# Start of both MoE layers reworked: first group loaded per tile with its norm split over two engines, later norms, PSUM clears and the x1 copy moved, width dispatch made a binary tree

A Trainium2 kernel in raw Bass, reviewed for correctness before it was run.

## The reference

~~~python
import numpy as np
import jax
import jax.numpy as jnp
def _softmax(x, axis=-1):
    return jax.nn.softmax(x, axis=axis)
def _gelu(x):
    return jax.nn.gelu(x, approximate=True)
def _silu(x):
    return jax.nn.silu(x)
def _sigmoid(x):
    return jax.nn.sigmoid(x)
def _layernorm(x, axis=-1, eps=1e-05):
    m = jnp.mean(x, axis=axis, keepdims=True)
    v = jnp.var(x, axis=axis, keepdims=True)
    return (x - m) / jnp.sqrt(v + eps)
def _scatter_add(tgt, idx, src, axis=0):
    return tgt.at[idx].add(src)
def _segment_sum(src, seg, n):
    return jax.ops.segment_sum(src, seg, n)
kernel_name = 'mk_macaron_d1_jaxref_r4_5462de'
def setup_inputs(seed: int=0):
    np.random.seed(seed)
    _w = jnp.asarray
    def _L0_attn_setup():
        import jax, jax.numpy as jnp
        import numpy as np
        from jax import lax
        B, L, D = (4, 512, 512)
        R = 512
        DH = D // 4
        key = jax.random.key(seed)
        ks = jax.random.split(key, 12)
        s = 0.02
        x = jax.random.normal(ks[0], (B, L, D), dtype=jnp.float32)
        Wu = jax.random.normal(ks[1], (R, D), dtype=jnp.float32) * s
        bu = jnp.zeros((R,), dtype=jnp.float32)
        Wv = jax.random.normal(ks[2], (R, D), dtype=jnp.float32) * s
        bv = jnp.zeros((R,), dtype=jnp.float32)
        Wg1 = jax.random.normal(ks[3], (DH, D), dtype=jnp.float32) * s
        bg1 = jnp.zeros((DH,), dtype=jnp.float32)
        Wg2 = jax.random.normal(ks[4], (R, DH), dtype=jnp.float32) * s
        bg2 = jnp.zeros((R,), dtype=jnp.float32)
        conv_w = jax.random.normal(ks[5], (D, 1, 3), dtype=jnp.float32) * s
        conv_b = jnp.zeros((D,), dtype=jnp.float32)
        return {'x': x, 'Wu': Wu, 'bu': bu, 'Wv': Wv, 'bv': bv, 'Wg1': Wg1, 'bg1': bg1, 'Wg2': Wg2, 'bg2': bg2, 'conv_w': conv_w, 'conv_b': conv_b}
    _L0_attn_in = _L0_attn_setup()
    def _L0_ffn_setup():
        import math
        import jax, jax.numpy as jnp
        import numpy as np
        NUM_EXPERTS = 8
        HIDDEN = 512
        INTER = 2048
        CAP_FACTOR = 1.25
        MIN_CAP = 4
        B, S = (4, 512)
        def _capacity(num_tokens: int, num_experts: int) -> int:
            cap = math.floor(CAP_FACTOR * num_tokens / num_experts)
            cap += cap % 2
            return max(cap, MIN_CAP)
        key = jax.random.key(seed)
        k1, k2, k3, k4 = jax.random.split(key, 4)
        std_h = math.sqrt(0.1 / HIDDEN)
        std_i = math.sqrt(0.1 / INTER)
        inputs = jax.random.normal(k1, (B, S, HIDDEN), dtype=jnp.float32)
        gate_weight = jax.random.normal(k2, (NUM_EXPERTS, HIDDEN), dtype=jnp.float32) * std_h
        wi = jax.random.normal(k3, (NUM_EXPERTS, HIDDEN, INTER), dtype=jnp.float32) * std_h
        wo = jax.random.normal(k4, (NUM_EXPERTS, INTER, HIDDEN), dtype=jnp.float32) * std_i
        return {'inputs': inputs, 'gate_weight': gate_weight, 'wi': wi, 'wo': wo}
    _L0_ffn_in = _L0_ffn_setup()
    _d = {'L0_attn_x': _L0_attn_in['x'], 'L0_attn_Wu': _L0_attn_in['Wu'], 'L0_attn_bu': _L0_attn_in['bu'], 'L0_attn_Wv': _L0_attn_in['Wv'], 'L0_attn_bv': _L0_attn_in['bv'], 'L0_attn_Wg1': _L0_attn_in['Wg1'], 'L0_attn_bg1': _L0_attn_in['bg1'], 'L0_attn_Wg2': _L0_attn_in['Wg2'], 'L0_attn_bg2': _L0_attn_in['bg2'], 'L0_attn_conv_w': _L0_attn_in['conv_w'], 'L0_attn_conv_b': _L0_attn_in['conv_b'], 'L0_ffn_gate_weight': _L0_ffn_in['gate_weight'], 'L0_ffn_wi': _L0_ffn_in['wi'], 'L0_ffn_wo': _L0_ffn_in['wo']}
    _x0 = _d['L0_attn_x']
    _d['L0_attn_x'] = jax.random.normal(jax.random.fold_in(jax.random.key(seed), 1), (2, 1024, 512), dtype=_x0.dtype)
    del _x0
    return _d
def reference(L0_attn_x, L0_attn_Wu, L0_attn_bu, L0_attn_Wv, L0_attn_bv, L0_attn_Wg1, L0_attn_bg1, L0_attn_Wg2, L0_attn_bg2, L0_attn_conv_w, L0_attn_conv_b, L0_ffn_gate_weight, L0_ffn_wi, L0_ffn_wo):
    def _L0_attn_ref(x, Wu, bu, Wv, bv, Wg1, bg1, Wg2, bg2, conv_w, conv_b):
        import jax, jax.numpy as jnp
        import numpy as np
        from jax import lax
        B, L, D = (4, 512, 512)
        R = 512
        DH = D // 4
        xc = jnp.transpose(x, (0, 2, 1))
        t = lax.conv_general_dilated(xc, conv_w, window_strides=(1,), padding=[(1, 1)], dimension_numbers=('NCH', 'OIH', 'NCH'), feature_group_count=D)
        t_out = jnp.transpose(t + conv_b[None, :, None], (0, 2, 1))
        u = jnp.einsum('bld,rd->blr', x, Wu) + bu
        v = jnp.einsum('bld,rd->blr', x, Wv) + bv
        h = jax.nn.relu(jnp.einsum('bld,hd->blh', x, Wg1) + bg1)
        gates = jax.nn.sigmoid(jnp.einsum('blh,rh->blr', h, Wg2) + bg2)
        u_gated = u * gates
        v_gated = v * gates
        k_cumsum = jnp.cumsum(u_gated, axis=1)
        global_out = k_cumsum * v_gated
        uv_term = jnp.einsum('blr,rd->bld', global_out, Wu.T[:R, :])
        return t_out + uv_term
    def _L0_ffn_ref(inputs, gate_weight, wi, wo):
        import math
        import jax, jax.numpy as jnp
        import numpy as np
        NUM_EXPERTS = 8
        HIDDEN = 512
        INTER = 2048
        CAP_FACTOR = 1.25
        MIN_CAP = 4
        B, S = (4, 512)
        def _capacity(num_tokens: int, num_experts: int) -> int:
            cap = math.floor(CAP_FACTOR * num_tokens / num_experts)
            cap += cap % 2
            return max(cap, MIN_CAP)
        b, s, h = inputs.shape
        tokens = inputs.reshape(-1, h)
        T = tokens.shape[0]
        E = gate_weight.shape[0]
        C = _capacity(T, E)
        logits = tokens.astype(jnp.float32) @ gate_weight.astype(jnp.float32).T
        probs = jax.nn.softmax(logits, axis=-1)
        top1 = jnp.argmax(logits, axis=-1)
        mask = jax.nn.one_hot(top1, E, dtype=jnp.int32)
        ranks = jnp.cumsum(mask, axis=0) - 1
        mask = mask * (ranks < C).astype(jnp.int32)
        ranks_tok = jnp.sum(mask * ranks, axis=-1)
        ranks_oh = jax.nn.one_hot(ranks_tok, C, dtype=jnp.float32)
        weight = mask.astype(probs.dtype) * probs
        combine_weights = weight[:, :, None] * ranks_oh[:, None, :]
        sec_mask = jax.lax.stop_gradient(combine_weights != 0).astype(inputs.dtype)
        dispatch = jnp.einsum('tec,th->ech', sec_mask, tokens)
        hmid = jnp.einsum('ech,ehi->eci', dispatch, wi)
        hmid = jax.nn.gelu(hmid, approximate=False)
        eout = jnp.einsum('eci,eih->ech', hmid, wo)
        out = jnp.einsum('tec,ech->th', combine_weights.astype(inputs.dtype), eout)
        return out.reshape(b, s, h)
    x = L0_attn_x
    x = x + 0.5 * _L0_ffn_ref(_layernorm(x, axis=-1), L0_ffn_gate_weight, L0_ffn_wi, L0_ffn_wo)
    x = x + _L0_attn_ref(_layernorm(x, axis=-1), L0_attn_Wu, L0_attn_bu, L0_attn_Wv, L0_attn_bv, L0_attn_Wg1, L0_attn_bg1, L0_attn_Wg2, L0_attn_bg2, L0_attn_conv_w, L0_attn_conv_b)
    x = x + 0.5 * _L0_ffn_ref(_layernorm(x, axis=-1), L0_ffn_gate_weight, L0_ffn_wi, L0_ffn_wo)
    return x
_drawn_inputs = setup_inputs
def setup_inputs(seed=0):
    import zlib
    import numpy as np
    out = dict(_drawn_inputs(seed))
    spreads = {'L0_attn_bu': (0.0, 0.1),
     'L0_attn_bv': (0.0, 0.1),
     'L0_attn_bg1': (0.0, 0.729),
     'L0_attn_bg2': (0.0, 0.1),
     'L0_attn_conv_b': (0.0, 0.1)}
    factors = {'L0_attn_conv_w': 5.368, 'L0_ffn_gate_weight': 8.0, 'L0_ffn_wi': 8.0, 'L0_ffn_wo': 8.0}
    for name, (base, spread) in spreads.items():
        noise = np.random.default_rng([zlib.crc32(name.encode()), seed]).standard_normal(out[name].shape)
        drawn = base * np.exp(spread * noise) if base else spread * noise
        out[name] = jnp.asarray(drawn.astype(out[name].dtype))
    for name, factor in factors.items():
        out[name] = (out[name] * factor).astype(out[name].dtype)
    return out
~~~

## The kernel before

This version passed the check below.

Parts that the change does not touch are left out, as marked.

~~~python
from contextlib import ExitStack
import concourse.bass as bass
from concourse import mybir
ALU = mybir.AluOpType
ACT = mybir.ActivationFunctionType
F32 = mybir.dt.float32
F32R = mybir.dt.float32r
BF16 = mybir.dt.bfloat16
I32 = mybir.dt.int32
AX_X = mybir.AxisListType.X
P = 128
BATCH, SEQ, D = 2, 1024, 512
T = BATCH * SEQ
TILES = T // P
DC = D // P
E, INTER = 8, 2048
CAP = 320
SLOTS = E * CAP
PARTS = [(0, 128), (128, 128), (256, 64)]
WIDTHS = (*range(208, CAP, 16), CAP)
GROUP = 4
GROUPS = TILES // GROUP
GT = GROUP * P
UNIT = 512
UNITS = INTER // UNIT
HALF = 256
STEPS = INTER // HALF
ICS = HALF // P
DH = D // 4
ROW = D + 4
W_COL, STD_COL, MEAN_COL, TOKEN_COL = range(D, ROW)
EPS = 1e-5
KB = 1024
GATE0, BU0, BV0, BG20, CB0, BG10, CW0, SMALL = 0, 32, 36, 40, 44, 48, 49, 64
def build_kernel(nc, x, wuT, wvT, wg1T, wg2T, small_in, wi, wo, out):
    x_tiles = x.rearrange("b (n p) d -> p (b n) d", p=P)
    out_tiles = out[0:T, :].rearrange("(n p) d -> p n d", p=P)
    disp = nc.dram_tensor("disp", [SLOTS + T, ROW], F32, kind="Internal").ap()
    x1 = nc.dram_tensor("x1", [T + SLOTS, D], F32, kind="Internal").ap()
    with ExitStack() as ctx:
# ... lines 41 to 129 left out
        acc = [ctx.enter_context(nc.psum_tensor(f"acc{k}", [P, 512], F32)) for k in range(4)]
        psH = [ctx.enter_context(nc.psum_tensor(f"psH{k}", [P, 512], F32)) for k in range(2)]
        psT = [ctx.enter_context(nc.psum_tensor(f"psT{k}", [P, 512], F32)) for k in range(2)]
        ps_logitT = [acc[k][0:E, :] for k in (0, 1)]
        ps_logit = [acc[k][:, 0:GROUP * E] for k in (0, 1)]
        ps_rank = [acc[k][:, 0:GROUP * E] for k in (2, 3)]
        def sem(name):
            return ctx.enter_context(nc.semaphore(name))
        class Layer:
            def __init__(self, n):
                self.var_done = sem(f"var_done{n}")
                self.rstd_done = sem(f"rstd_done{n}")
                self.xn_done = sem(f"xn_done{n}")
                self.cols_done = sem(f"cols_done{n}")
                self.slots_set = sem(f"slots_set{n}")
                self.xT_done = sem(f"xT_done{n}")
                self.xT_copied = sem(f"xT_copied{n}")
                self.logits_done = sem(f"logits_done{n}")
                self.lgT_copied = sem(f"lgT_copied{n}")
                self.lg_turned = sem(f"lg_turned{n}")
                self.lg_copied = sem(f"lg_copied{n}")
                self.diff_done = sem(f"diff_done{n}")
                self.exp_done = sem(f"exp_done{n}")
                self.oh_done = sem(f"oh_done{n}")
                self.before_done = sem(f"before_done{n}")
                self.rank_done = sem(f"rank_done{n}")
                self.rank_used = sem(f"rank_used{n}")
                self.taken_done = sem(f"taken_done{n}")
                self.rows_done = sem(f"rows_done{n}")
                self.scattered = sem(f"scattered{n}")
                self.wi_in = [sem(f"wi_in{n}_{k}") for k in range(2)]
                self.wo_in = [sem(f"wo_in{n}_{k}") for k in range(2)]
# ... lines 162 to 174 left out
                self.dt_hi = sem(f"dt_hi{n}")
                self.dt_lo = sem(f"dt_lo{n}")
                self.outT_done = sem(f"outT_done{n}")
                self.rows_set = sem(f"rows_set{n}")
                self.meta = sem(f"meta{n}")
                self.may_send = sem(f"may_send{n}")
                self.xr_done = sem(f"xr_done{n}")
                self.out_dve = sem(f"out_dve{n}")
                self.kept = sem(f"kept{n}")
                self.res_out = sem(f"res_out{n}")
                self.eotok_free = sem(f"eotok_free{n}")
        layers = [Layer(0), Layer(1)]
        x_in = [sem(f"x_in{k}") for k in range(GROUPS)]
        small_loaded = sem("small_loaded")
        w_raw_in = sem("w_raw_in")
        uv_hi = sem("uv_hi")
        uv_lo = sem("uv_lo")
        g_hi = sem("g_hi")
        g_lo = sem("g_lo")
        pool_const = sem("pool_const")
        dve_const = sem("dve_const")
        zero_out = sem("zero_out")
        dve_seq = sem("dve_seq")
        x1_tile = [sem(f"x1_tile{j}") for j in range(GROUP)]
        x1_in = [sem(f"x1_in{g}") for g in range(1, GROUPS)]
        n_xn0 = sem("n_xn0")
        n_var = sem("n_var")
        n_rstd = sem("n_rstd")
        n_xn = sem("n_xn")
        n_T = sem("n_T")
# ... lines 205 to 219 left out
        d_tap = sem("d_tap")
        d_conv = sem("d_conv")
        p_conv = sem("p_conv")
        d_addc = sem("d_addc")
        p_uv = sem("p_uv")
        d_addu = sem("d_addu")
        block = ctx.enter_context(nc.Block())
        HELD = [(0, psT[0]), (2, psH[1]), (1, psT[1])]
        RING = 1 + 3 * DC
        @block.sync
        def _(sp):
            sp.dma_start(small[:, :], small_in).then_inc(small_loaded, 16)
            for g in range(GROUPS):
                sp.dma_start(xt[:, g * GROUP:(g + 1) * GROUP, :],
                             x_tiles[:, g * GROUP:(g + 1) * GROUP, :]).then_inc(x_in[g], 16)
            sp.wait_ge(dve_const, 1)
            for k in range(4):
                rows = SLOTS // 4
                sp.dma_start(disp[k * rows:(k + 1) * rows, 0:TOKEN_COL].rearrange("(p r) d -> p r d", p=P),
                             zeros[:, :].rearrange("p (r d) -> p r d", d=TOKEN_COL)).then_inc(zero_out, 16)
            def load_wi(s, e, u, k):
                sp.dma_start(raw_wi[k][:, :, :],
                             wi[bass.ds(e, 1), :, u * UNIT:(u + 1) * UNIT]
                             .rearrange("a (c p) i -> p (a c) i", p=P)).then_inc(s.wi_in[k], 16)
            def load_wo(s, e, u, k):
                sp.dma_start(raw_wo[k][:, :, :],
                             wo[bass.ds(e, 1), u * UNIT:(u + 1) * UNIT, :]
                             .rearrange("a (c p) d -> p (a c) d", p=P)).then_inc(s.wo_in[k], 16)
            for n, s in enumerate(layers):
                if n == 1:
                    for g in range(GROUPS - 1):
                        sp.wait_ge(d_addu, GROUP * (g + 1))
                        q = slice(g * GROUP, (g + 1) * GROUP)
                        sp.dma_start(out_tiles[:, q, :], xt[:, q, :]).then_inc(s.kept, 16)
                    sp.wait_ge(d_addu, TILES)
                for k in range(2):
                    load_wi(s, 0, k, k)
                for k in range(2):
                    load_wo(s, 0, k, k)
                if n == 0:
                    sp.dma_start(x1[0:T, :], x.rearrange("b l d -> (b l) d")).then_inc(s.kept, 16)
                    sp.wait_ge(s.xn_done, GROUPS)
                    sp.dma_start(raw_u[0][:, :, :], wuT.rearrange("(c p) r -> p c r", p=P)).then_inc(w_raw_in, 16)
                    sp.dma_start(raw_u[1][:, :, :], wvT.rearrange("(c p) r -> p c r", p=P)).then_inc(w_raw_in, 16)
                    sp.dma_start(raw_g1[:, :, :], wg1T.rearrange("(c p) r -> p c r", p=P)).then_inc(w_raw_in, 16)
                    sp.dma_start(raw_g2[:, :], wg2T).then_inc(w_raw_in, 16)
                else:
                    q = slice((GROUPS - 1) * GROUP, TILES)
                    sp.dma_start(out_tiles[:, q, :], xt[:, q, :]).then_inc(s.kept, 16)
                def ahead(e, k, s=s):
                    done = e * STEPS + 2 * (k + 1)
                    sp.wait_ge(s.wi_lo, done)
                    load_wi(s, e + (k + 2) // UNITS, (k + 2) % UNITS, k % 2)
                    sp.wait_ge(s.wo_lo, done)
                    load_wo(s, e + (k + 2) // UNITS, (k + 2) % UNITS, k % 2)
                with sp.Fori(0, E - 1) as e:
                    for k in range(UNITS):
                        ahead(e, k)
                for k in range(UNITS - 2):
                    ahead(E - 1, k)
                if n == 0:
                    sp.wait_ge(uv_lo, 2 * DC)
                    sp.wait_ge(g_lo, 2)
                    sp.wait_ge(s.res_out, 48 * E)
                    x1_tiles = x1[0:T, :].rearrange("(n p) d -> p n d", p=P)
                    for j in range(GROUP):
                        sp.dma_start(xt[:, j, :], x1_tiles[:, j, :]).then_inc(x1_tile[j], 16)
                    for g in range(1, GROUPS):
                        q = slice(g * GROUP, (g + 1) * GROUP)
                        sp.dma_start(xt[:, q, :], x1_tiles[:, q, :]).then_inc(x1_in[g - 1], 16)
            sp.wait_ge(layers[1].res_out, 48 * E)
        @block.gpsimd
        def _(pool):
# ... lines 293 to 301 left out
            pool.iota(desc[:, :, :], [[-1, E], [0, GROUP]], base=E, channel_multiplier=0,
                      allow_small_or_imprecise_dtypes=True).then_inc(pool_const, 1)
            pool.iota(slot0[:, :, :], [[CAP, E], [0, GROUP]], base=-1, channel_multiplier=0,
                      allow_small_or_imprecise_dtypes=True).then_inc(pool_const, 1)
            pool.iota(spare[:, :], [[P, TILES]], base=SLOTS, channel_multiplier=1,
                      allow_small_or_imprecise_dtypes=True).then_inc(pool_const, 1)
            pool.iota(slot_rows[:, :], [[1, SLOTS // P]], base=T, channel_multiplier=SLOTS // P,
                      allow_small_or_imprecise_dtypes=True).then_inc(pool_const, 1)
            def power(g, var_sem, rstd_sem):
                pool.wait_ge(var_sem, g + 1)
                q = slice(g * GROUP, (g + 1) * GROUP)
                pool.tensor_tensor(rstd[:, q], var[:, q], expo[:, q], ALU.pow).then_inc(rstd_sem, 1)
                pool.wait_ge(rstd_sem, 2 * g + 1)
                pool.tensor_tensor(shift[:, q], neg_mean[:, q], rstd[:, q], ALU.mult).then_inc(rstd_sem, 1)
            def columns(g, s):
                pool.wait_ge(s.rstd_done, 2 * g + 2)
                q = slice(g * GROUP, (g + 1) * GROUP)
                pool.tensor_tensor(xn[:, q, STD_COL], var[:, q], rstd[:, q], ALU.mult).then_inc(s.cols_done, 1)
                pool.tensor_copy(xn[:, q, MEAN_COL], mv[:, q, 0]).then_inc(s.cols_done, 1)
            def scatter(g, s):
                pool.wait_ge(s.rows_done, g + 1)
                pool.wait_ge(s.xn_done, g + 1)
                pool.wait_ge(s.slots_set, 1)
                pool.wait_ge(s.rows_set, 16)
                pool.wait_ge(s.cols_done, 2 * g + 2)
                if s is layers[0] and g == 0:
                    pool.wait_ge(zero_out, 64)
                for t in range(g * GROUP, (g + 1) * GROUP):
                    pool.indirect_dma_start(disp[:, :], bass.IndirectOffsetOnAxis(ap=to_row[:, t:t + 1], axis=0),
                                            xn[:, t, :], None).then_inc(s.scattered, 16)
            def load_tokens(s, e):
                pool.dma_start(dtok[:, 0:2, :], disp[bass.ds(e * CAP, 256), :]
                               .rearrange("(c p) d -> p c d", p=P)).then_inc(s.dtok_in, 16)
                pool.dma_start(dtok[0:64, 2, :], disp[bass.ds(e * CAP + 256, 64), :]).then_inc(s.dtok_in, 16)
            def set_rows(s):
                pool.dma_start(disp[0:SLOTS, TOKEN_COL].rearrange("(p r) -> p r", p=P),
                               slot_rows[:, :], allow_slow_non_contiguous=True).then_inc(s.rows_set, 16)
            s0 = layers[0]
            for n, s in enumerate(layers):
                pool.sem_inc(s.eotok_free, 1)
                pool.iota(xn[:, :, TOKEN_COL], [[P, TILES]], base=0, channel_multiplier=1,
                          allow_small_or_imprecise_dtypes=True).then_inc(s.slots_set, 1)
                if n == 0:
# ... lines 345 to 369 left out
                pool.wait_ge(s.slots_set, 2)
                pool.wait_ge(s.scattered, 16 * TILES)
                load_tokens(s, 0)
                pool.wait_ge(s.kept, 16 if n == 0 else 16 * GROUPS)
                target = (x1, out)[n]
                def expert(e, last, s=s, target=target):
                    pool.wait_ge(s.tokT_done, DC * e + DC)
                    pool.wait_ge(s.xr_done, 3 * e + 3)
# ... lines 378 to 387 left out
                    pool.sem_inc(s.eotok_free, 1)
                with pool.Fori(0, E - 1) as e:
                    expert(e, False)
                expert(E - 1, True)
        @block.scalar
        def _(act):
            copy = ACT.Copy
            for n, s in enumerate(layers):
                act.sem_inc(s.gelu_done, ICS)
                act.sem_inc(s.eoT_done, 1)
                def norm(g, rstd_sem, xn_sem, tiles=GROUP):
                    act.wait_ge(rstd_sem, 2 * (g + 1))
                    for t in range(g * GROUP, g * GROUP + tiles):
                        ins = act.activation(xn[:, t, 0:D], xt[:, t, :], ACT.Identity,
                                             bias=shift[:, t:t + 1], scale=rstd[:, t:t + 1])
                    ins.then_inc(xn_sem, 1)
                def copy_tokens(g, s=s):
                    for c in range(DC):
                        act.wait_ge(s.xT_done, DC * g + c + 1)
                        if c == 0 and g >= 2:
                            act.wait_ge(s.logits_done, g - 1)
                        act.activation(xTt[:, g % 2, c, :], psT[c % 2][:, :], copy).then_inc(s.xT_copied, 1)
                def exps(g, s=s):
                    act.wait_ge(s.diff_done, g + 1)
                    act.activation(sel[:, g % 2], sel[:, g % 2], ACT.Exp).then_inc(s.exp_done, 1)
                if n == 0:
                    norm(0, s.rstd_done, s.xn_done)
                for g in range(GROUPS):
                    if n == 0 and g + 1 < GROUPS:
                        norm(g + 1, s.rstd_done, s.xn_done)
                    copy_tokens(g)
                    if g >= 2:
                        exps(g - 2)
                exps(GROUPS - 2)
                exps(GROUPS - 1)
                act.preload_act_table(ACT.Gelu)
                def wi_split(e, step, s=s):
                    k = (step // 2) % 2
                    if step % 2 == 0:
                        act.wait_ge(s.wi_in[k], 32 * e + 16 * (step // 4 + 1))
                    act.wait_ge(s.h_ready, ICS * STEPS * e + ICS * (step + 1))
                    act.activation(wih[:, step % 2, :, :],
                                   raw_wi[k][:, :, (step % 2) * HALF:(step % 2 + 1) * HALF],
                                   copy).then_inc(s.wi_hi, 1)
                def wo_split(e, step, s=s):
# ... lines 433 to 436 left out
                    act.activation(woh[:, step % 2, :, :],
                                   raw_wo[k][:, (step % 2) * ICS:(step % 2 + 1) * ICS, :],
                                   copy).then_inc(s.wo_hi, 1)
                def tokens(e, c, s=s):
                    act.wait_ge(s.tokT_done, DC * e + c + 1)
                    act.activation(dth[:, c, :], psT[c % 2][:, 0:CAP], copy).then_inc(s.dt_hi, 1)
                wi_split(0, 0)
                wi_split(0, 1)
                wo_split(0, 0)
                for c in range(DC):
                    tokens(0, c)
                def expert(e, last, s=s):
                    for step in range(STEPS):
                        act.wait_ge(s.ht_lo, STEPS * e + step + 1)
# ... lines 451 to 480 left out
                    for c in range(DC):
                        act.wait_ge(s.acc_done, DC * e + c + 1)
                        act.activation(eoT[:, c, :], acc[c][:, 0:CAP], copy).then_inc(s.eoT_done, 1)
                with act.Fori(0, E - 1) as e:
                    expert(e, False)
# ... lines 486 to 529 left out
                for g in range(GROUPS):
                    for c in range(DC):
                        i = DC * g + c
                        u = RING * g + 1 + 3 * c
                        if c == 3 and g + 1 < GROUPS:
                            copy_xT(g + 1)
                        act.wait_ge(p_ring, u + 1)
                        if i >= 1:
                            act.wait_ge(d_vg, i)
                        act.activation(gate[:, :], acc[u % 4][:, :], ACT.Sigmoid,
                                       bias=small[:, BG20 + c:BG20 + c + 1]).then_inc(a_gate, 1)
                        if c >= 1:
                            glob_hi(i - 1)
                        if c == 1:
                            conv_mid(g)
                        if c == 2 and g + 1 < GROUPS:
                            norm(g + 1, n_rstd, n_xn)
                    if g + 1 < GROUPS:
                        split_xT(g + 1)
                        relu(g + 1)
                    glob_hi(DC * g + DC - 1)
                    if g >= 2:
                        norm(g - 2, nxt.rstd_done, nxt.xn_done)
                for g in range(GROUPS - 2, GROUPS):
                    norm(g, nxt.rstd_done, nxt.xn_done)
        @block.vector
        def _(dve):
            seq = [0]
            def then(ins):
                ins.then_inc(dve_seq, 1)
                seq[0] += 1
            def settle():
                dve.wait_ge(dve_seq, seq[0])
            def lo(out, full, hi):
                return dve.tensor_tensor(out, full, hi.bitcast(F32), ALU.subtract)
            def moments(g, var_sem, loaded):
                q = slice(g * GROUP, (g + 1) * GROUP)
                for j in range(GROUP):
                    if loaded and (j == 0 or loaded[j] is not loaded[j - 1]):
                        dve.wait_ge(loaded[j], 16)
                    then(dve.bn_stats(stats[:, j, :], xt[:, g * GROUP + j, :]))
                settle()
                for j in range(GROUP):
                    then(dve.bn_aggr(mv[:, g * GROUP + j, :], stats[:, j, :]))
                settle()
                then(dve.tensor_scalar(neg_mean[:, q], mv[:, q, 0], -1.0, None, ALU.mult))
                settle()
                dve.tensor_scalar(var[:, q], mv[:, q, 1], EPS, None, ALU.add).then_inc(var_sem, 1)
            by_t = "p e t -> p t e"
            def over(a, k):
                return t4[:, a, k:k + 1, :].to_broadcast(each)
            def choose(g, s):
                a = g % 2
                dve.wait_ge(s.logits_done, g + 1)
                dve.tensor_copy(lgT[:, :], ps_logitT[a]).then_inc(s.lgT_copied, 1)
                dve.wait_ge(s.lg_turned, g + 1)
                dve.tensor_copy(lg[:, :, :], ps_logit[a].rearrange("p (t e) -> p e t", e=E)
                                ).then_inc(s.lg_copied, 1)
                dve.wait_ge(s.lg_copied, g + 1)
                then(dve.tensor_reduce(t4[:, a, 0, :], lg[:, :, :].rearrange(by_t), AX_X, ALU.max))
                settle()
                dve.tensor_tensor(sel[:, a], lg[:, :, :], over(a, 0), ALU.subtract).then_inc(s.diff_done, 1)
                then(dve.tensor_tensor(r8[:, a], lg[:, :, :], over(a, 0), ALU.is_equal))
                settle()
                then(dve.tensor_tensor(r8[:, a], r8[:, a], desc[:, :, :], ALU.mult))
                settle()
                then(dve.tensor_reduce(t4[:, a, 1, :], r8[:, a].rearrange(by_t), AX_X, ALU.max))
                settle()
                dve.tensor_tensor(ohb[:, a], desc[:, :, :], over(a, 1), ALU.is_equal).then_inc(s.oh_done, 1)
                dve.wait_ge(s.oh_done, g + 1)
                then(dve.tensor_reduce(lg[:, :, 0], ohb[:, a], AX_X, ALU.add))
                then(dve.tensor_tensor(r8[:, a], slot0[:, :, :], ohb[:, a], ALU.mult))
                settle()
                then(dve.tensor_tensor(so_far[:, :], so_far[:, :], lg[:, :, 0], ALU.add))
                then(dve.tensor_reduce(t4[:, a, 5, :], r8[:, a].rearrange(by_t), AX_X, ALU.add))
                settle()
                dve.tensor_copy(before[:, g + 1, :], so_far[:, :]).then_inc(s.before_done, 1)
            def rows(g, s):
# ... lines 608 to 610 left out
                dve.tensor_tensor(r8[:, a], ps_rank[a].rearrange("p (e t) -> p e t", e=E), ohb[:, a],
                                  ALU.mult).then_inc(s.rank_used, 1)
                dve.wait_ge(s.exp_done, g + 1)
                then(dve.tensor_reduce(t4[:, a, 2, :], sel[:, a].rearrange(by_t), AX_X, ALU.add))
                dve.wait_ge(s.rank_used, g + 1)
                then(dve.tensor_reduce(t4[:, a, 4, :], r8[:, a].rearrange(by_t), AX_X, ALU.add))
                settle()
                then(dve.reciprocal(t4[:, a, 3, :], t4[:, a, 2, :]))
                then(dve.tensor_scalar(t4[:, a, 6, :], t4[:, a, 4, :], float(CAP), None, ALU.is_le))
                then(dve.tensor_tensor(t4[:, a, 7, :], t4[:, a, 4, :], t4[:, a, 5, :], ALU.add))
                settle()
                then(dve.tensor_tensor(t4[:, a, 8, :], t4[:, a, 7, :], spare[:, q], ALU.subtract))
                then(dve.scalar_tensor_tensor(xn[:, q, W_COL], t4[:, a, 3, :], 0.5, t4[:, a, 6, :],
                                              ALU.mult, ALU.mult))
                settle()
                then(dve.tensor_tensor(t4[:, a, 8, :], t4[:, a, 8, :], t4[:, a, 6, :], ALU.mult))
                settle()
                dve.tensor_tensor(to_row[:, q], t4[:, a, 8, :], spare[:, q], ALU.add).then_inc(s.rows_done, 1)
            def all_taken(s):
                dve.wait_ge(s.rank_done, GROUPS + 1)
                dve.tensor_copy(taken[:, :], ps_logit[0][:, 0:E]).then_inc(s.taken_done, 1)
            def start_count(s):
                then(dve.memset(so_far[:, :], 0.0))
                dve.memset(before[:, 0, :], 0.0).then_inc(s.before_done, 1)
            dve.memset(zeros[:, :], 0.0).then_inc(dve_const, 1)
            for bank in (*acc, *psH):
                then(dve.memset(bank[:, :], 0.0))
            then(dve.memset(one_col[:, :], 1.0))
            for n, s in enumerate(layers):
                dve.sem_inc(s.ht_lo, 2)
                dve.sem_inc(s.out_dve, 3)
                start_count(s)
                if n == 0:
                    for g in range(2):
                        moments(g, s.var_done, [x_in[g]] * GROUP)
                    dve.wait_ge(pool_const, 10)
                for g in range(GROUPS):
                    if n == 0 and g + 2 < GROUPS:
                        moments(g + 2, s.var_done, [x_in[g + 2]] * GROUP)
                    choose(g, s)
                    if g >= 1:
                        rows(g - 1, s)
                rows(GROUPS - 1, s)
                all_taken(s)
                def wi_split(e, step, s=s):
                    k = (step // 2) % 2
                    dve.wait_ge(s.wi_hi, STEPS * e + step + 1)
                    lo(wil[:, step % 2, :, :], raw_wi[k][:, :, (step % 2) * HALF:(step % 2 + 1) * HALF],
                       wih[:, step % 2, :, :]).then_inc(s.wi_lo, 1)
                def wo_split(e, step, s=s):
                    k = (step // 2) % 2
                    dve.wait_ge(s.wo_hi, STEPS * e + step + 1)
                    lo(wol[:, step % 2, :, :], raw_wo[k][:, (step % 2) * ICS:(step % 2 + 1) * ICS, :],
                       woh[:, step % 2, :, :]).then_inc(s.wo_lo, 1)
                def tokens(e, c, s=s):
                    dve.wait_ge(s.dt_hi, DC * e + c + 1)
                    lo(dtl[:, c, :], psT[c % 2][:, 0:CAP], dth[:, c, :]).then_inc(s.dt_lo, 1)
                wi_split(0, 0)
                wi_split(0, 1)
                wo_split(0, 0)
                for c in range(DC):
                    tokens(0, c)
                def expert(e, last, s=s):
                    for step in range(STEPS):
                        k = step % 2
# ... lines 676 to 707 left out
                    for i, (k, bank) in enumerate(HELD):
                        m = PARTS[k][1]
                        dve.wait_ge(s.outT_done, 3 * e + i + 1)
                        dve.scalar_tensor_tensor(eotok[0:m, k, :], bank[0:m, :], slot_w[0:m, k:k + 1],
                                                 xr[0:m, k, :], ALU.mult, ALU.add).then_inc(s.out_dve, 1)
                with dve.Fori(0, E - 1) as e:
                    expert(e, False)
# ... lines 715 to 736 left out
                def chain(g, c):
# ... lines 738 to 745 left out
                    dve.scalar_tensor_tensor(ug[:, :], acc[(u + 1) % 4][:, :], small[:, BU0 + c:BU0 + c + 1],
                                             gate[:, :], ALU.add, ALU.mult).then_inc(d_ug, 1)
                    if i >= 1:
                        glob_lo(i - 1)
# ... lines 750 to 754 left out
                    dve.scalar_tensor_tensor(vg[c % 2][:, :], acc[(u + 2) % 4][:, :],
                                             small[:, BV0 + c:BV0 + c + 1],
                                             gate[:, :], ALU.add, ALU.mult).then_inc(d_vg, 1)
                    settle()
                    dve.wait_ge(d_vg, i + 1)
                    if g % 2 == 0:
                        then(dve.tensor_copy(carry[:, c:c + 1], ug[:, GT - 1:GT]))
                    dve.tensor_tensor(vg[c % 2][:, :], vg[c % 2][:, :], ug[:, :], ALU.mult).then_inc(d_glob, 1)
                def tap(g, k):
                    q = place(g) + k - 1
# ... lines 765 to 768 left out
                    for c in range(DC):
                        dve.wait_ge(d_tap if k else a_conv, DC * g + c + 1)
                        dve.scalar_tensor_tensor(
                            convT[:, c, :], xT[:, c, q:q + GT],
                            small[:, CW0 + 3 * c + k:CW0 + 3 * c + k + 1], convT[:, c, :],
                            ALU.mult, ALU.add).then_inc(d_conv if k else d_tap, 1)
                def add_conv(g):
                    for w in range(GROUP * g, GROUP * (g + 1)):
                        dve.wait_ge(p_conv, w + 1)
                        dve.tensor_tensor(xt[:, w, :], psT[w % 2][:, :], xt[:, w, :], ALU.add).then_inc(d_addc, 1)
                def add_uv(w):
                    dve.wait_ge(p_uv, w + 1)
                    dve.wait_ge(d_addc, w + 1)
                    dve.tensor_tensor(xt[:, w, :], psH[w % 2][:, :], xt[:, w, :], ALU.add).then_inc(d_addu, 1)
                def next_moments(g):
                    dve.wait_ge(d_addu, GROUP * (g + 1))
                    moments(g, nxt.var_done, None)
                moments(0, n_var, x1_tile)
                dve.wait_ge(n_rstd, 1)
                for t in range(GROUP // 2, GROUP):
                    ins = dve.tensor_scalar(xn[:, t, 0:D], xt[:, t, :], mv[:, t, 0:1], rstd[:, t:t + 1],
                                            ALU.subtract, ALU.mult)
                ins.then_inc(n_xn0, 1)
                xT_lo(0)
                split_h(0)
                for g in range(GROUPS):
                    more = g + 1 < GROUPS
                    for c in range(DC):
                        chain(g, c)
                        if c == 0:
                            if g >= 2:
                                add_uv(GROUP * (g - 2) + 3)
                            if g >= 1:
                                add_conv(g - 1)
                        elif g >= 1:
                            add_uv(GROUP * (g - 1) + c - 1)
                        if c == 1 and more:
                            moments(g + 1, n_var, [x1_in[g]] * GROUP)
                        if c == 2:
                            tap(g, 0)
# ... lines 809 to 823 left out
        def _(pe):
            def product(out, lhs, rhs, first, last):
                (lh, ll), (rh, rl) = lhs, rhs
                pe.matmul(out, lh, rh, start=first, stop=False)
                pe.matmul(out, lh, rl, start=False, stop=False)
                return pe.matmul(out, ll, rh, start=False, stop=last)
            pe.wait_ge(pool_const, 10)
            for n, s in enumerate(layers):
                pe.sem_inc(s.h_ready, 2 * ICS)
                pe.sem_inc(s.mm2_done, 2)
                def turn(g, s=s):
                    pe.wait_ge(s.xn_done, g + 1)
                    for c in range(DC):
                        i = DC * g + c
                        if i >= 2:
                            pe.wait_ge(s.xT_copied, i - 1)
                        for j in range(GROUP):
                            ins = pe.transpose(psT[c % 2][:, j * P:(j + 1) * P],
                                               xn[:, GROUP * g + j, c * P:(c + 1) * P], ident[:, :])
                        ins.then_inc(s.xT_done, 1)
                def logits(g, s=s):
                    pe.wait_ge(s.xT_copied, DC * g + DC)
                    if g == 0:
                        pe.wait_ge(small_loaded, 16)
                    if g >= 2:
# ... lines 849 to 918 left out
                def turn_out(e, s=s):
                    pe.wait_ge(s.dt_lo, DC * (e + 1) + DC)
                    for c in range(DC):
                        pe.wait_ge(s.eoT_done, 1 + DC * e + c + 1)
                        for i, (k, bank) in enumerate(HELD):
                            q, m = PARTS[k]
                            ins = pe.transpose(bank[0:m, c * P:(c + 1) * P], eoT[:, c, q:q + m], ident[:, :])
                            if c == 0 and i == 0:
                                ins.then_inc(s.mm2_done, 1)
                            if c == DC - 1:
                                ins.then_inc(s.outT_done, 1)
                for c in range(DC):
                    turn_tokens(0, c)
                def expert(e, w):
                    mm1(e, 0, w)
                    for step in range(1, STEPS):
                        mm1(e, step, w)
                        if step == STEPS - 1:
                            turn_tokens(e + 1, 0)
                            turn_tokens(e + 1, 1)
                        mm2(e, step - 1, w).then_inc(s.mm2_done, 1)
                    turn_tokens(e + 1, 2)
                    turn_tokens(e + 1, 3)
                    mm2(e, STEPS - 1, w).then_inc(s.acc_done, 1)
                    turn_out(e)
                def at_width(e, tokens, widths):
                    if len(widths) == 1:
                        expert(e, widths[0])
                        return
                    with pe.If(tokens < widths[0] + 1):
                        expert(e, widths[0])
                    with pe.Else():
                        at_width(e, tokens, widths[1:])
                pe.wait_ge(s.taken_done, 1)
                pe.wait_ge(s.dt_lo, DC)
                with pe.Fori(0, E) as e:
                    at_width(e, pe.value_load(taken[0:1, bass.ds(e, 1)]), WIDTHS)
                if n == 1:
                    break
                used = [0]
                def bank():
                    u = used[0]
                    if u >= 4:
                        g, k = divmod(u - 4, RING)
                        if k == 0:
# ... lines 964 to 967 left out
                    used[0] += 1
                    return acc[u % 4][:, :]
                turned = []
                def turn_bank(freed_by, value):
                    k = len(turned)
                    if k >= 2:
                        pe.wait_ge(*turned[k - 2])
                    turned.append((freed_by, value))
                    return psT[k % 2]
                def turn_group(g):
                    pe.wait_ge(n_xn, g + 1)
                    if g == 0:
                        pe.wait_ge(n_xn0, 1)
                    for c in range(DC):
                        to = turn_bank(n_xT, DC * g + c + 1)
# ... lines 983 to 1046 left out
def kernel(L0_attn_x, L0_attn_Wu, L0_attn_bu, L0_attn_Wv, L0_attn_bv, L0_attn_Wg1, L0_attn_bg1, L0_attn_Wg2,
# ... lines 1048 to 1074 left out
    for name, a in arrays.items():
        a = np.ascontiguousarray(a)
        sent[f"in_{name}"] = a
        args.append(nc.dram_tensor(f"in_{name}", a.shape, mybir.dt.from_np(a.dtype), kind="ExternalInput").ap())
    out = nc.dram_tensor("out_x", (T + SLOTS, D), F32, kind="ExternalOutput").ap()
# ... lines 1080 to 1082 left out
~~~

## The change

The change shortens the critical path into each routing phase. In layer 0 the first group of x arrives tile by tile, and its normalisation is shared between the scalar and vector engines, as the mixer already does. The PSUM clears and the DRAM copy of x into x1 move off the start, and layer 1's last two group norms are interleaved with its token copies. The tensor engine now picks the expert width through a balanced tree of branches instead of a linear chain.

~~~diff
--- before.py
+++ after.py
@@ -16,9 +16,9 @@
 E, INTER = 8, 2048
 CAP = 320
 SLOTS = E * CAP
 PARTS = [(0, 128), (128, 128), (256, 64)]
-WIDTHS = (*range(208, CAP, 16), CAP)
+WIDTHS = (208, *range(224, CAP, 16), CAP)
 GROUP = 4
 GROUPS = TILES // GROUP
 GT = GROUP * P
 UNIT = 512
@@ -139,8 +139,9 @@
             def __init__(self, n):
                 self.var_done = sem(f"var_done{n}")
                 self.rstd_done = sem(f"rstd_done{n}")
                 self.xn_done = sem(f"xn_done{n}")
+                self.xn_done0 = sem(f"xn_done0_{n}")
                 self.cols_done = sem(f"cols_done{n}")
                 self.slots_set = sem(f"slots_set{n}")
                 self.xT_done = sem(f"xT_done{n}")
                 self.xT_copied = sem(f"xT_copied{n}")
@@ -183,9 +184,10 @@
                 self.kept = sem(f"kept{n}")
                 self.res_out = sem(f"res_out{n}")
                 self.eotok_free = sem(f"eotok_free{n}")
         layers = [Layer(0), Layer(1)]
-        x_in = [sem(f"x_in{k}") for k in range(GROUPS)]
+        x_tile = [sem(f"x_tile{j}") for j in range(GROUP)]
+        x_in = [sem(f"x_in{g}") for g in range(1, GROUPS)]
         small_loaded = sem("small_loaded")
         w_raw_in = sem("w_raw_in")
         uv_hi = sem("uv_hi")
         uv_lo = sem("uv_lo")
@@ -228,11 +230,13 @@
         RING = 1 + 3 * DC
         @block.sync
         def _(sp):
             sp.dma_start(small[:, :], small_in).then_inc(small_loaded, 16)
-            for g in range(GROUPS):
+            for j in range(GROUP):
+                sp.dma_start(xt[:, j, :], x_tiles[:, j, :]).then_inc(x_tile[j], 16)
+            for g in range(1, GROUPS):
                 sp.dma_start(xt[:, g * GROUP:(g + 1) * GROUP, :],
-                             x_tiles[:, g * GROUP:(g + 1) * GROUP, :]).then_inc(x_in[g], 16)
+                             x_tiles[:, g * GROUP:(g + 1) * GROUP, :]).then_inc(x_in[g - 1], 16)
             sp.wait_ge(dve_const, 1)
             for k in range(4):
                 rows = SLOTS // 4
                 sp.dma_start(disp[k * rows:(k + 1) * rows, 0:TOKEN_COL].rearrange("(p r) d -> p r d", p=P),
@@ -256,8 +260,9 @@
                     load_wi(s, 0, k, k)
                 for k in range(2):
                     load_wo(s, 0, k, k)
                 if n == 0:
+                    sp.wait_ge(s.scattered, 16 * TILES)
                     sp.dma_start(x1[0:T, :], x.rearrange("b l d -> (b l) d")).then_inc(s.kept, 16)
                     sp.wait_ge(s.xn_done, GROUPS)
                     sp.dma_start(raw_u[0][:, :, :], wuT.rearrange("(c p) r -> p c r", p=P)).then_inc(w_raw_in, 16)
                     sp.dma_start(raw_u[1][:, :, :], wvT.rearrange("(c p) r -> p c r", p=P)).then_inc(w_raw_in, 16)
@@ -320,8 +325,10 @@
                 pool.tensor_copy(xn[:, q, MEAN_COL], mv[:, q, 0]).then_inc(s.cols_done, 1)
             def scatter(g, s):
                 pool.wait_ge(s.rows_done, g + 1)
                 pool.wait_ge(s.xn_done, g + 1)
+                if g == 0 and n == 0:
+                    pool.wait_ge(s.xn_done0, 1)
                 pool.wait_ge(s.slots_set, 1)
                 pool.wait_ge(s.rows_set, 16)
                 pool.wait_ge(s.cols_done, 2 * g + 2)
                 if s is layers[0] and g == 0:
@@ -410,12 +417,14 @@
                 def exps(g, s=s):
                     act.wait_ge(s.diff_done, g + 1)
                     act.activation(sel[:, g % 2], sel[:, g % 2], ACT.Exp).then_inc(s.exp_done, 1)
                 if n == 0:
-                    norm(0, s.rstd_done, s.xn_done)
+                    norm(0, s.rstd_done, s.xn_done, GROUP // 2)
                 for g in range(GROUPS):
                     if n == 0 and g + 1 < GROUPS:
                         norm(g + 1, s.rstd_done, s.xn_done)
+                    if n == 1 and g >= 2:
+                        norm(g, s.rstd_done, s.xn_done)
                     copy_tokens(g)
                     if g >= 2:
                         exps(g - 2)
                 exps(GROUPS - 2)
@@ -549,10 +558,8 @@
                         relu(g + 1)
                     glob_hi(DC * g + DC - 1)
                     if g >= 2:
                         norm(g - 2, nxt.rstd_done, nxt.xn_done)
-                for g in range(GROUPS - 2, GROUPS):
-                    norm(g, nxt.rstd_done, nxt.xn_done)
         @block.vector
         def _(dve):
             seq = [0]
             def then(ins):
@@ -574,8 +581,14 @@
                 settle()
                 then(dve.tensor_scalar(neg_mean[:, q], mv[:, q, 0], -1.0, None, ALU.mult))
                 settle()
                 dve.tensor_scalar(var[:, q], mv[:, q, 1], EPS, None, ALU.add).then_inc(var_sem, 1)
+            def norm_half(rstd_sem, xn0_sem):
+                dve.wait_ge(rstd_sem, 1)
+                for t in range(GROUP // 2, GROUP):
+                    ins = dve.tensor_scalar(xn[:, t, 0:D], xt[:, t, :], mv[:, t, 0:1], rstd[:, t:t + 1],
+                                            ALU.subtract, ALU.mult)
+                ins.then_inc(xn0_sem, 1)
             by_t = "p e t -> p t e"
             def over(a, k):
                 return t4[:, a, k:k + 1, :].to_broadcast(each)
             def choose(g, s):
@@ -632,27 +645,28 @@
             def start_count(s):
                 then(dve.memset(so_far[:, :], 0.0))
                 dve.memset(before[:, 0, :], 0.0).then_inc(s.before_done, 1)
             dve.memset(zeros[:, :], 0.0).then_inc(dve_const, 1)
-            for bank in (*acc, *psH):
-                then(dve.memset(bank[:, :], 0.0))
             then(dve.memset(one_col[:, :], 1.0))
             for n, s in enumerate(layers):
                 dve.sem_inc(s.ht_lo, 2)
                 dve.sem_inc(s.out_dve, 3)
                 start_count(s)
                 if n == 0:
-                    for g in range(2):
-                        moments(g, s.var_done, [x_in[g]] * GROUP)
+                    moments(0, s.var_done, x_tile)
+                    norm_half(s.rstd_done, s.xn_done0)
+                    for g in range(1, GROUPS):
+                        moments(g, s.var_done, [x_in[g - 1]] * GROUP)
                     dve.wait_ge(pool_const, 10)
                 for g in range(GROUPS):
-                    if n == 0 and g + 2 < GROUPS:
-                        moments(g + 2, s.var_done, [x_in[g + 2]] * GROUP)
                     choose(g, s)
                     if g >= 1:
                         rows(g - 1, s)
                 rows(GROUPS - 1, s)
                 all_taken(s)
+                if n == 0:
+                    for bank in (*acc, *psH):
+                        then(dve.memset(bank[:, :], 0.0))
                 def wi_split(e, step, s=s):
                     k = (step // 2) % 2
                     dve.wait_ge(s.wi_hi, STEPS * e + step + 1)
                     lo(wil[:, step % 2, :, :], raw_wi[k][:, :, (step % 2) * HALF:(step % 2 + 1) * HALF],
@@ -783,13 +797,9 @@
                 def next_moments(g):
                     dve.wait_ge(d_addu, GROUP * (g + 1))
                     moments(g, nxt.var_done, None)
                 moments(0, n_var, x1_tile)
-                dve.wait_ge(n_rstd, 1)
-                for t in range(GROUP // 2, GROUP):
-                    ins = dve.tensor_scalar(xn[:, t, 0:D], xt[:, t, :], mv[:, t, 0:1], rstd[:, t:t + 1],
-                                            ALU.subtract, ALU.mult)
-                ins.then_inc(n_xn0, 1)
+                norm_half(n_rstd, n_xn0)
                 xT_lo(0)
                 split_h(0)
                 for g in range(GROUPS):
                     more = g + 1 < GROUPS
@@ -832,8 +842,10 @@
                 pe.sem_inc(s.h_ready, 2 * ICS)
                 pe.sem_inc(s.mm2_done, 2)
                 def turn(g, s=s):
                     pe.wait_ge(s.xn_done, g + 1)
+                    if g == 0 and s is layers[0]:
+                        pe.wait_ge(s.xn_done0, 1)
                     for c in range(DC):
                         i = DC * g + c
                         if i >= 2:
                             pe.wait_ge(s.xT_copied, i - 1)
@@ -944,12 +956,13 @@
                 def at_width(e, tokens, widths):
                     if len(widths) == 1:
                         expert(e, widths[0])
                         return
-                    with pe.If(tokens < widths[0] + 1):
-                        expert(e, widths[0])
+                    half = len(widths) // 2
+                    with pe.If(tokens < widths[half - 1] + 1):
+                        at_width(e, tokens, widths[:half])
                     with pe.Else():
-                        at_width(e, tokens, widths[1:])
+                        at_width(e, tokens, widths[half:])
                 pe.wait_ge(s.taken_done, 1)
                 pe.wait_ge(s.dt_lo, DC)
                 with pe.Fori(0, E) as e:
                     at_width(e, pe.value_load(taken[0:1, bass.ds(e, 1)]), WIDTHS)
~~~

## The check

The check is the build for the chip, then a run in the instruction-level simulator with its race detector on. The run must end, and the outputs must be finite and agree with the reference within bounds. The ways it can end:

A. it passes
B. a data race: two accesses to the same memory (SBUF, PSUM or DRAM) that nothing orders, a PSUM bank conflict among them
C. a semaphore race: a wait that different increments can meet, or an increment or clear that is not ordered with a wait and can change what the wait sees
D. deadlock or hang: instructions wait on each other for ever, whether the build finds the cycle, the simulator stops, or the run times out
E. NaN or inf turns up in an output or on the way
F. wrong values: finite, but they differ from the reference by more than the check allows
G. a read of memory that was never written or still holds another tile's data, or an access out of bounds
H. the build refuses the kernel: no space, an operand or instruction that the hardware rules do not allow, or a check of the builder such as low-precision accumulation
I. the chip stops the program with an error

## The review, before the run

**Split norm of group 0, layer 0.** ACT writes `xn` tiles 0 and 1 and raises `xn_done`. DVE writes tiles 2 and 3 in `norm_half` and raises `xn_done0`.
- Readers: PE `turn(0)` waits for both. Pool `scatter(0)` waits for both under `g == 0 and n == 0`, where `n` is the enclosing loop variable at call time.
- `norm_half` reads `mv`, settled inside `moments(0)`. It reads `rstd` after `rstd_done >= 1`, which is the `pow` of `power(0)` and needs only `var_done >= 1`. There is no cycle.
- One increment on the last of two DVE instructions is the pattern that `n_xn0` already used.

**`xt` overwritten by `raw_u` and the other raw weights.** These probably share space with `xt`, since the load waits for `xn_done`. That semaphore is not raised by DVE's reads of tiles 2 and 3, but at `GROUPS` it still covers them: norm 3 follows `power(3)`, which follows the `var_done` of `moments(3)`, and DVE issues that after `norm_half`. The new `sp.wait_ge(s.scattered, 16 * TILES)` covers them too: scatter 0 follows `xn_done0`, and 256 is the full total of 16 DMAs. The order holds transitively.

**SP blocked on the scatter.** The scatter needs `zero_out`, the x loads and pool's `rows_set`; the SP transfers among them are issued before the new wait. Pool waits for `kept` only after its scatters and `load_tokens`. No cycle, and `x1` is still filled before any expert writes to it.

**x loads.** There are four `x_tile` semaphores and three `x_in`. `moments(0, ..., x_tile)` waits for each, because neighbouring entries differ. Groups 1 to 3 index `x_in[g - 1]`. The net gain is five semaphores.

**PSUM clears after `all_taken`.** This place deserves the least trust.
- Earlier writers: DVE has waited for `rank_done >= GROUPS + 1`, so PE's routing matmuls into `acc` are complete. DVE itself reads those banks earlier, in order.
- Later writers: `taken_done` is raised before the clears, so it does not protect them. PE also waits for `dt_lo >= DC` before the expert loop, and the four `tokens(0, c)` follow the memsets in DVE order. `turn_tokens(0, c)` touches only `psT`.
- Unwritten reads before the clears: `ps_logitT` is eight partitions by 512 columns, the width of a group's logits. `ps_logit` and `ps_rank` are 32 columns, filled by four turned blocks or by the rank product. `taken` reads columns 0 to 7 of `acc[0]`, already written by the turns. Layer 1 routes with no clear of its own, so no sum depends on zeros. Columns from the chosen width to 320 are zero before expert 0.

**Layer 1 norms 2 and 3 moved.** ACT's order is now copy 0, copy 1, norm 2, copy 2, exps 0, norm 3, copy 3, exps 1.
- Counts: two `xn_done` increments in the mixer and two here make four. The early increments satisfy `turn(0)` and `turn(1)`.
- Deadlock: norm 3 now follows exps 0, which needs PE to have turned logits 0. Before, `turn(3)` already needed `xT_copied` 13, which came after exps 0, so PE must turn logits 0 before `turn(3)`. Norm 2 needs only `turn(1)` finished.
- Reuse: copy 0 no longer follows DVE's last `next_moments`. It does follow PE's `turn(0)`, which PE issues after its last mixer product. What can remain on DVE is the last `add_uv` and moments, which use `psH`, `xt` and the statistics. `xTt` coexists with `xt` and the statistics in layer 0, so it cannot share their space. The last `add_conv` read of `psT` should be ordered through PE's `d_addu` waits; `turn(0)` itself already started without norms 2 and 3 before.
- `logits(0)` overwrites `acc[0]` after ACT's final `glob_hi`, behind the last DVE chain.

**Moments hoisted before `choose(0)`.** `stats` is reused only after the settle following `bn_aggr`; the other slices are per group.

**Width tree.** `WIDTHS` still has the same eight values. The first test is `tokens < 257`, then 225 or 289, and each leaf takes the smallest sufficient width. An `If` nested inside a then-body is a new shape; the matching `Else` still directly follows its own `If`.

**Numerics.** `(x - mean) * rstd` on two tiles differs from the fused form only by rounding.

Chances: A 86%, B 5%, C 1%, D 3%, E 1%, F 1%, G 1%, H 2%, I 0%.

Forecast: A

## The result

The version failed with a data race.

~~~text
RaceCondition: Single-core race (core 0)
WRITE(acc0) without proper synchronization with prior op READ(acc0) which is DVE instruction #139, but this WRITE is only synchronized with DVE instructions through #137.
Prior Instruction I-1933 : DVE TensorCopy wait:S[rank_done0]>=5 out=[dt.int32@taken_73_set:[[8, 128], [1, 8]]] in=[dt.float32@acc0_set:[[512, 128], [1, 8]]]  update:S[taken_done0]++1
Current Instruction I-1934 : DVE Memset out=[dt.float32@acc0_set:[[512, 128], [1, 512]]] mode=Const constant=0  update:S[dve_seq]++1
~~~

## The repair

A later version passed the same check. Against the failing version:

~~~diff
--- before.py
+++ after.py
@@ -658,18 +658,19 @@
                         moments(g, s.var_done, [x_in[g - 1]] * GROUP)
                     dve.wait_ge(pool_const, 10)
                 for g in range(GROUPS):
                     choose(g, s)
                     if g >= 1:
                         rows(g - 1, s)
                 rows(GROUPS - 1, s)
                 all_taken(s)
                 if n == 0:
+                    dve.wait_ge(s.taken_done, 1)
                     for bank in (*acc, *psH):
                         then(dve.memset(bank[:, :], 0.0))
                 def wi_split(e, step, s=s):
                     k = (step // 2) % 2
                     dve.wait_ge(s.wi_hi, STEPS * e + step + 1)
                     lo(wil[:, step % 2, :, :], raw_wi[k][:, :, (step % 2) * HALF:(step % 2 + 1) * HALF],
                        wih[:, step % 2, :, :]).then_inc(s.wi_lo, 1)
                 def wo_split(e, step, s=s):
                     k = (step // 2) % 2
~~~

## Why

The fault is in the PSUM clears that moved to follow `all_taken(s)`.

`all_taken` ends with `dve.tensor_copy(taken[:, :], ps_logit[0][:, 0:E]).then_inc(s.taken_done, 1)`. `ps_logit` is defined as `[acc[k][:, 0:GROUP * E] for k in (0, 1)]`, so this copy reads columns 0 to 7 of `acc[0]`. The next DVE instruction in layer 0 is the first trip of `for bank in (*acc, *psH):`, a memset over all 512 columns of `acc[0]`. The write overlaps the read, and DVE waits for nothing between them.

The message agrees.
- The prior instruction is the TensorCopy that waits for `rank_done0` at 5, which is `GROUPS + 1` with 16 tiles in groups of 4.
- The current instruction is the Memset of `acc0`, with the next instruction number.

The bound "through #137" can be counted from the code.
- The last wait that DVE makes on its own work is the final `settle()` in `rows(GROUPS - 1, s)`. It covers the multiply into `t4[:, a, 8, :]`, which fits #137.
- The add into `to_row` follows and raises `rows_done`, which DVE does not wait for. That fits #138.
- The TensorCopy is #139. It raises `taken_done`, which PE waits for and DVE does not.
- The wait for `rank_done` adds nothing. It precedes the copy's execution, so it cannot order the copy's completion before anything.

The numbering is inferred from the code, but it matches the tool's 137 and 139 with one instruction between them.

The version before had no such hazard. Its clears came before `start_count` and before any reader of the banks. Moving them put the clears of the four `acc` banks after DVE's own reads of those banks.

The other DVE reads of these banks in the routing phase come before #137, so the bound in the message covers them.
- In `choose`, DVE waits for `lg_turned` after the `lgT` copy has raised `lgT_copied`, and for `lg_copied` after the `lg` copy.
- In `rows`, DVE waits for `rank_used` after reading `ps_rank`, which lies in `acc[2]` and `acc[3]`.
- Only the `taken` copy, DVE's last PSUM read of the routing phase, had no such wait after it.

The repair is one line, `dve.wait_ge(s.taken_done, 1)`, placed before the clears under `if n == 0:`. Layer 0's `taken_done` is raised once, by this copy, so the wait can be met only when the copy has completed. The copy stands earlier in DVE's own stream, so the wait cannot deadlock. This is a cure: it orders the read before the write, and does not hide the access from the checker.

The repair changes nothing else, and the repaired version passed the same check. The per-tile loads, the split norm, the moved norms, the later `x1` copy and the branch tree therefore did not cause this failure, and they pass as they stand. The same holds for the clears against the later expert matmuls, which `dt_lo` guards.

The evidence does not settle whether `taken` would ever have held wrong values. The detector objects to missing order, and no wrong output was shown.

## On a chip

This is not settled by anything shown: the Trainium skill's page "VectorE: DVE Perf Modes" reports stale data for an unguarded read after a write on the same engine, but gives no measurement of a write after a read, and a small eight-column read ahead of the memset may well finish first. If the memset did overtake the read, `taken` would hold zeros and, by the code, the smallest width of 208 would be chosen, leaving the later slots of any expert with more than 208 tokens uncomputed.

## The review in hindsight

The review picked the right place, "This place deserves the least trust", and then closed it with "DVE itself reads those banks earlier, in order." That assumed program order on DVE orders a read before a following write, without checking for a wait between them.

The review also wrote that "`taken_done` is raised before the clears, so it does not protect them". That is right for PE's later writes, but the review considered the semaphore only as PE's guard, and did not ask whether DVE itself waited for it.

The code answered before any run. The DVE block waits on its own completions throughout, with `settle()`, `dve.wait_ge(s.lg_copied, g + 1)` and `dve.wait_ge(s.rank_used, g + 1)`. Listing the last reader of each cleared bank and the next own-engine wait after it leaves `acc[0]` with none: `all_taken` ends in the copy, and the memset follows at once. B was given 5%.

## What to carry to other kernels

When an initialisation is moved from the start of a kernel to a later point, list the last reader of every buffer it writes and find the wait that orders that reader, even when the reader is on the same engine. Here the race detector did not take program order on DVE as ordering a read before an overlapping write. A semaphore raised for another engine orders nothing for the raising engine's next instruction unless the raising engine waits for it, or for something that follows it.
